# A change to a kernel

A Trainium2 kernel in raw Bass. Each change is traced through the code before it is run; then its result is given, and at the end why.

## The inputs

From the reference program:

~~~python
kernel_name = 'mk_vit_tower_d1_tok_img1024_r4_64fd41'
~~~

The reference program's inputs, by name, type and shape:

~~~text
x: float32 [4, 5, 128, 128]
L0_tok_W: float32 [320, 256]
L0_tok_gamma: float32 [256]
L0_attn_ln_w: float32 [256]
L0_attn_ln_b: float32 [256]
L0_attn_W_qkv: float32 [256, 768]
L0_attn_b_qkv: float32 [768]
L0_attn_W_proj: float32 [256, 256]
L0_attn_b_proj: float32 [256]
L0_ffn_router_w: float32 [256, 8]
L0_ffn_w_in: float32 [8, 256, 256]
L0_ffn_b_in: float32 [8, 256]
L0_ffn_w_out: float32 [8, 256, 256]
L0_ffn_b_out: float32 [8, 256]
~~~

## The kernel

This version passes the check below. Parts that the changes do not touch are left out, as marked.

~~~python
from contextlib import ExitStack
import concourse.bass as bass
from concourse import mybir
F32 = mybir.dt.float32
F32R = mybir.dt.float32r
BF16 = mybir.dt.bfloat16
U32 = mybir.dt.uint32
ALU = mybir.AluOpType
ACT = mybir.ActivationFunctionType
AX = mybir.AxisListType.X
P = 128
B, N, D, H, DH, E = 4, 256, 256, 16, 16, 8
NT = N // P
NC = D // P
KF = 107
NF = 3
EPS = 1e-5
SCALE = DH ** -0.5
Q_PIECE = [0, 0, 1, 1, 0, 2]
K_PIECE = [0, 1, 0, 1, 2, 0]
SLOTS = len(Q_PIECE)
MROW = SLOTS * DH
KSC = MROW + 3
BY_SWDGE = ((1, 0), (1, 2), (1, 5))
G = 4
def build(nc, xT, w_tok, w_attn, w_in, w_out, columns, row_params, b_out, out):
    with ExitStack() as ctx:
        def sb(name, shape, dt=F32):
            return ctx.enter_context(nc.sbuf_tensor(name, shape, dt))
        def sem(name):
            return ctx.enter_context(nc.semaphore(name))
        bank = [ctx.enter_context(nc.psum_tensor(f"bank{i}", [P, 512], F32)) for i in range(8)]
        ps_s, ps_t, ps_l1 = bank[0:2], bank[2:4], bank[4:6]
        ps_l2, ps_x = bank[6], bank[7]
        cols = sb("cols", [P, P + E + 2 * NC + 4 + E * NC])
        at = [0]
        def columns_of(n):
            at[0] += n
            return cols[:, at[0] - n:at[0]]
        ident, iota, lnw, lnb, bqk = (columns_of(n) for n in (P, E, NC, NC, 4))
        bin_ = columns_of(E * NC).rearrange("p (e c) -> p e c", c=NC)
# ... lines 42 to 54 left out
        OV, OP, OR = 4 * P, 4 * P + D, 4 * P + 2 * D
# ... lines 56 to 66 left out
        def part(a):
            used[0] += a * D
            return stage_o[:, used[0] - a * D:used[0]].rearrange("p (a n) -> p a n", a=a)
        oT, weighted = part(G), part(NT)
        acc, g = [part(NT), part(NT)], [part(NC), part(NC)]
# ... lines 72 to 118 left out
        s_lgmax, s_gate, s_gateT, s_accini, s_acc = sem("s_lgmax"), sem("s_gate"), sem("s_gateT"), sem("s_accini"), sem("s_acc")
# ... lines 120 to 125 left out
        s_wahi, s_wihi, s_wohi = sem("s_wahi"), sem("s_wihi"), sem("s_wohi")
        s_znT, s_p0, s_qkf, s_exp = sem("s_znT"), sem("s_p0"), sem("s_qkf"), sem("s_exp")
        s_oT, s_othi, s_x2hi, s_lgT, s_ex = sem("s_oT"), sem("s_othi"), sem("s_x2hi"), sem("s_lgT"), sem("s_ex")
        s_mrow, s_identb, s_warm = sem("s_mrow"), sem("s_identb"), sem("s_warm")
        s_gelu, s_ghi, s_weighted = sem("s_gelu"), sem("s_ghi"), sem("s_weighted")
        pool_own, s_ones, s_nhalf, s_rstd = sem("pool_own"), sem("s_ones"), sem("s_nhalf"), sem("s_rstd")
        s_wilo, s_wolo, s_glo = sem("s_wilo"), sem("s_wolo"), sem("s_glo")
        s_rem, s_p1, s_p2 = ([sem(f"s_{n}{i}") for i in range(2)] for n in ("rem", "p1_", "p2_"))
        def stacked(images):
            return 16 * (2 * SLOTS * images - len(BY_SWDGE))
        out_v = out.rearrange("b (t p) d -> b p t d", p=P)
        def half(bk, i):
            return bk[:, i * N:(i + 1) * N]
        def both(bk):
            return bk[:, :].rearrange("p (t n) -> p t n", n=N)
        def two(i):
            return slice(2 * i, 2 * i + 2)
        def ps_tok(b):
            return ps_l2 if b == 1 else ps_x
        def ps_qk(b, i):
            return {(0, 1): ps_l1[0], (1, 0): ps_l2}.get((b, i), ps_x)
        def ps_v(b):
            return {0: ps_l1[1], 1: ps_l2}.get(b, ps_x)
        def ps_pv(b, i):
            return (ps_s if b else ps_l1)[i]
        def ps_expert(b, e):
            return ps_x if b == B - 1 and e % 2 else ps_l2
        ps_last = [ps_x, ps_s[0]]
        def slot(st, s):
            return st[s * DH:(s + 1) * DH, :, :].rearrange("d (h m) n -> d h (m n)", m=2)
        block = ctx.enter_context(nc.Block())
        @block.sync
        def _(sp):
            def load_x(b):
                if b >= 1:
                    sp.wait_ge(s_xlo, b)
                sp.dma_start(x_raw[:], xT[:, :, b * N:(b + 1) * N]).then_inc(d_x, 16)
            def stack(b):
                if b >= 1:
                    sp.wait_ge(s_ST, H * b)
                for i, (st, table) in enumerate(((q_st, Q_PIECE), (k_st, K_PIECE))):
                    for pc in range(3):
                        if pc == 0:
                            sp.wait_ge(s_p0, 2 * b + i + 1)
                        else:
                            sp.wait_ge((s_p1, s_p2)[pc - 1][i], b + 1)
                        for s in range(SLOTS):
                            if table[s] == pc and not (b == 0 and (i, s) in BY_SWDGE):
                                sp.dma_start(slot(st, s), piece[pc][:, two(i), :]).then_inc(d_stack, 16)
            def max_rows(b, hh):
                sp.wait_ge(s_mrow, 2 * b + hh + 1)
                sp.dma_start(q_st[MROW:KSC, hh * 8:hh * 8 + 8, :], m_row[:]).then_inc(d_m[hh], 16)
            sp.dma_start(wt_raw, w_tok).then_inc(d_wt, 16)
            load_x(0)
# ... lines 180 to 202 left out
        def _(pool):
            n_own = [0]
            def link(ins):
                n_own[0] += 1
                ins.then_inc(pool_own, 1)
                pool.wait_ge(pool_own, n_own[0])
            def rsqrt(k):
                pool.wait_ge(s_mv, k + 1)
                link(pool.tensor_scalar(var_eps[:], mv[:, :, 1], EPS, None, ALU.add))
                pool.tensor_tensor(rstd[:], var_eps[:], nhalf[:], ALU.pow).then_inc(s_rstd, 1)
            def g_low(b, e):
                k = E * b + e
                pool.wait_ge(s_gelu, k + 1)
                pool.wait_ge(s_ghi, k + 1)
                if k >= 2:
                    pool.wait_ge(s_l2, k - 1)
                pool.tensor_tensor(g_lo[e % 2][:], g[e % 2][:], g_hi[e % 2][:].bitcast(F32), ALU.subtract).then_inc(s_glo, 1)
            def add_weighted(b, e):
                n_weighted[0] += 1
                pool.wait_ge(s_weighted, n_weighted[0])
                if e == 0:
                    pool.wait_ge(s_accini, b + 1)
                else:
                    pool.wait_ge(s_acc, E * b + e)
                pool.tensor_tensor(acc[b % 2][:], weighted[:], acc[b % 2][:], ALU.add).then_inc(s_acc, 1)
            def wi_low(experts, last=False):
                ins = pool.tensor_tensor(wi_lo[:, experts], wi_raw[:, experts], wi_hi[:, experts].bitcast(F32), ALU.subtract)
                if last:
                    ins.then_inc(s_wilo, 1)
            def wo_low():
                pool.tensor_tensor(wo_lo[:], wo_raw, wo_hi[:].bitcast(F32), ALU.subtract).then_inc(s_wolo, 1)
            n_weighted = [0]
            pool.memset(nhalf[:], -0.5).then_inc(s_nhalf, 1)
            pool.wait_ge(s_nhalf, 1)
            pool.memset(v_aug[:, :, :, DH:2 * DH], 1.0).then_inc(s_ones, 1)
            pool.wait_ge(s_ones, 1)
            pool.memset(k_st[MROW:KSC, :, :], 1.0).then_inc(s_ones, 1)
            pool.wait_ge(s_ones, 2)
            for i in range(3):
                rsqrt(ln_index(0, i))
            pool.wait_ge(s_wihi, 1)
            wi_low(slice(0, 4))
            rsqrt(ln_index(1, 0))
            for i, s in BY_SWDGE:
                pc = (Q_PIECE, K_PIECE)[i][s]
                if pc == 0:
                    pool.wait_ge(s_p0, i + 1)
                else:
                    pool.wait_ge((s_p1, s_p2)[pc - 1][i], 1)
                pool.dma_start(slot((q_st, k_st)[i], s), piece[pc][:, two(i), :]).then_inc(d_stack_pool, 16)
            rsqrt(ln_index(1, 1))
            rsqrt(ln_index(1, 2))
            wi_low(slice(4, E), last=True)
            pool.wait_ge(s_wohi, 1)
            wo_low()
            for t in range(B + 1):
                now, front, moe = t < B, 1 <= t < B - 1, t >= 1
                if moe:
                    g_low(t - 1, 0)
                if t >= 2:
                    add_weighted(t - 2, 7)
                if moe:
                    g_low(t - 1, 1)
                    add_weighted(t - 1, 0)
                    g_low(t - 1, 2)
                    add_weighted(t - 1, 1)
                    g_low(t - 1, 3)
                if front:
                    for i in range(3):
                        rsqrt(ln_index(t + 1, i))
                if moe:
                    g_low(t - 1, 4)
                    g_low(t - 1, 5)
                if now:
                    rsqrt(ln_index(t, 3))
                if moe:
                    g_low(t - 1, 6)
                if moe and now:
                    g_low(t - 1, 7)
        @block.scalar
        def _(act):
            act.dma_start(cols[:], columns).then_inc(d_cols, 16)
            act.dma_start(rowp[:], row_params.partition_broadcast(P)).then_inc(d_rowp, 16)
            act.dma_start(bo[:], b_out).then_inc(d_bo, 16)
            def znT_out(b):
                act.wait_ge(s_znTp, b + 1)
                if b == 0:
                    act.wait_ge(d_cols, 16)
                if b >= 1:
                    act.wait_ge(s_znlo, b)
                    act.wait_ge(s_znhi, b)
                act.activation(znT[:, 0, :], half(ps_tok(b), 0), ACT.Identity, bias=lnb[:, 0:1], scale=lnw[:, 0:1])
                act.activation(znT[:, 1, :], half(ps_tok(b), 1), ACT.Identity, bias=lnb[:, 1:2],
                               scale=lnw[:, 1:2]).then_inc(s_znT, 1)
            def qk_out(b, i):
# ... lines 298 to 301 left out
                for m in range(2):
                    last = act.activation(piece[0][:, 2 * i + m, :], half(ps_qk(b, i), m), ACT.Identity,
                                          bias=bqk[:, 2 * i + m:2 * i + m + 1])
                last.then_inc(s_p0, 1)
                for m in range(2):
                    last = act.activation(qk[:, 2 * i + m, :], half(ps_qk(b, i), m), ACT.Identity,
                                          bias=bqk[:, 2 * i + m:2 * i + m + 1])
                last.then_inc(s_qkf, 1)
            n_warm = [0]
            def load_table(func):
                if n_warm[0]:
                    act.wait_ge(s_warm, n_warm[0])
                else:
                    act.wait_ge(s_nhalf, 1)
                n_warm[0] += 1
                act.activation(warm[:], nhalf[:, 0:1], func).then_inc(s_warm, 1)
            def max_rows_out(b, hh):
                k = 2 * b + hh
                act.wait_ge(s_mT, k + 1)
                if k >= 1:
                    act.wait_ge(d_m[(k - 1) % 2], 16 * ((k - 1) // 2 + 1))
                act.activation(m_row[:], ps_x[0:3 * H // 2, 0:N], ACT.Copy).then_inc(s_mrow, 1)
            def exp(b, h):
                act.wait_ge(s_ST, H * b + h + 1)
                if b == 0 and h == 0:
                    act.wait_ge(s_wilo, 1)
                if H * b + h >= 2 * G:
                    act.wait_ge(s_pv, (H * b + h - 2 * G) // G + 1)
                act.activation(probs[:, h % (2 * G), :, :], both(ps_t[h % 2]), ACT.Exp, scale=SCALE).then_inc(s_exp, 1)
            def o_out(b):
                act.wait_ge(s_pv, G * (b + 1))
                if b == 0:
                    act.wait_ge(s_wolo, 1)
                if b >= 1:
                    act.wait_ge(s_onTp, b)
                for i in range(2):
                    last = act.activation(oT[:, 2 * i:2 * i + 2, :], both(ps_pv(b, i)), ACT.Copy)
                last.then_inc(s_oT, 1)
            def oT_high(b):
                act.wait_ge(s_onTp, b + 1)
                if b >= 1:
                    act.wait_ge(s_proj, b)
                act.activation(oT_hi[:], both(ps_s[0]), ACT.Copy).then_inc(s_othi, 1)
            def x2T_high(b):
                act.wait_ge(s_x2Tp, b + 1)
                if b >= 2:
                    act.wait_ge(s_l1, E * (b - 1))
                act.activation(x2T_hi[b % 2][:], both(ps_t[0]), ACT.Copy).then_inc(s_x2hi, 1)
            def logits(b):
                act.wait_ge(s_lgTp, b + 1)
                if b >= 1:
                    act.wait_ge(s_lgp, b)
                act.activation(lgT, ps_t[1][0:E, 0:N], ACT.Copy).then_inc(s_lgT, 1)
            def logits_exp(b):
                act.wait_ge(s_lgmax, b + 1)
                for tt in range(NT):
                    last = act.activation(ex[:, tt, :], ps_t[0][:, tt * E:(tt + 1) * E], ACT.Exp, bias=lg_max[:, tt:tt + 1])
                last.then_inc(s_ex, 1)
            def gelu(b, e):
                k = E * b + e
                act.wait_ge(s_l1, k + 1)
                if k >= 2:
                    act.wait_ge(s_glo, k - 1)
                for hc in range(NC):
                    last = act.activation(g[e % 2][:, hc, :], half(ps_l1[e % 2], hc), ACT.Gelu_apprx_tanh,
                                          bias=bin_[:, e, hc:hc + 1])
                last.then_inc(s_gelu, 1)
                act.wait_ge(s_gelu, k + 1)
                if k >= 2:
                    act.wait_ge(s_l2, k - 1)
                act.activation(g_hi[e % 2][:], g[e % 2][:], ACT.Copy).then_inc(s_ghi, 1)
            def weigh(b, e):
                act.wait_ge(s_l2, E * b + e + 1)
                if e == 0:
                    act.wait_ge(s_gate, b + 1)
                if b > 0 or e > 0:
                    act.wait_ge(s_acc, E * b + e)
                for tt in range(NT):
                    last = act.activation(weighted[:, tt, :], half(ps_expert(b, e), tt), ACT.Copy,
                                          scale=gate[b % 2][:, tt, e:e + 1])
                last.then_inc(s_weighted, 1)
            act.wait_ge(d_wa, 16)
            act.activation(wa_hi[:, :, 0:OR + E], wa_raw, ACT.Copy).then_inc(s_wahi, 1)
            act.wait_ge(d_wi, 16)
            act.activation(wi_hi[:], wi_raw, ACT.Copy).then_inc(s_wihi, 1)
            act.wait_ge(d_cols, 16)
            act.activation(ident_b[:], ident, ACT.Copy).then_inc(s_identb, 1)
            znT_out(0)
            act.wait_ge(d_wo, 16)
            act.activation(wo_hi[:], wo_raw, ACT.Copy).then_inc(s_wohi, 1)
            qk_out(0, 0)
            qk_out(0, 1)
            for t in range(B + 1):
                now, front, moe = t < B, 1 <= t < B - 1, t >= 1
                if t == 0:
                    znT_out(1)
                if moe:
                    gelu(t - 1, 0)
                if t >= 2:
                    weigh(t - 2, 7)
                if moe:
                    gelu(t - 1, 1)
                    weigh(t - 1, 0)
                if now:
                    max_rows_out(t, 0)
                if moe:
                    gelu(t - 1, 2)
                    weigh(t - 1, 1)
                    gelu(t - 1, 3)
                if moe and now:
                    load_table(ACT.Exp)
                if now:
                    for h in range(H):
                        exp(t, h)
                        if h == (1 if t else 3):
                            max_rows_out(t, 1)
                if moe and now:
                    load_table(ACT.Gelu_apprx_tanh)
                if now:
                    o_out(t)
                if moe:
                    gelu(t - 1, 4)
                if front:
                    znT_out(t + 1)
                if now:
                    oT_high(t)
                if moe:
                    gelu(t - 1, 5)
                if front:
                    qk_out(t + 1, 0)
                if moe:
                    gelu(t - 1, 6)
                if front:
                    qk_out(t + 1, 1)
                if now:
                    x2T_high(t)
                if moe:
                    gelu(t - 1, 7)
                if moe and now:
                    load_table(ACT.Exp)
                if now:
                    logits(t)
                    logits_exp(t)
                    load_table(ACT.Gelu_apprx_tanh)
        @block.vector
        def _(dve):
            n_own = [0]
            def link(ins):
                n_own[0] += 1
                ins.then_inc(dve_own, 1)
                dve.wait_ge(dve_own, n_own[0])
            def moments(src, k, meanwhile=None):
                for tt in range(NT):
                    ins = dve.bn_stats(stats[:, tt, :], src[:, tt, :])
                link(ins)
                if k >= 1:
                    dve.wait_ge(s_rstd, k)
                for tt in range(NT):
                    ins = dve.bn_aggr(mv[:, tt, :], stats[:, tt, :])
                ins.then_inc(s_mv, 1)
                if meanwhile:
                    meanwhile()
                dve.wait_ge(s_rstd, k + 1)
            def normed(dst, src):
                for tt in range(NT):
                    ins = dve.tensor_scalar(dst[:, tt, :], src[:, tt, :], mv[:, tt, 0:1], rstd[:, tt:tt + 1],
                                            ALU.subtract, ALU.mult)
                return ins
            def split_x(b):
                dve.wait_ge(d_x, 16 * (b + 1))
                if b >= 1:
                    dve.wait_ge(s_tok, b)
                link(dve.tensor_copy(x_hi[:], x_raw[:]))
                dve.tensor_tensor(x_lo[:], x_raw[:], x_hi[:].bitcast(F32), ALU.subtract).then_inc(s_xlo, 1)
            def wa_low(cols_, chunk):
                dve.wait_ge(s_wahi, 1)
                dve.tensor_tensor(wa_lo[:, chunk, cols_], wa_raw[:, chunk, cols_], wa_hi[:, chunk, cols_].bitcast(F32),
                                  ALU.subtract).then_inc(s_wa, 1)
            def first_norm(b, meanwhile=None):
                dve.wait_ge(s_tok, b + 1)
                tok = both(ps_tok(b))
                moments(tok, ln_index(b, 0), meanwhile)
                link(normed(z, tok))
                if b == 0:
                    dve.wait_ge(d_rowp, 16)
                for tt in range(NT):
                    ins = dve.tensor_tensor(h0[:, tt, :], z[:, tt, :], gam, ALU.mult)
                link(ins)
            def later_norms(b, meanwhile=(None, None)):
                moments(h0, ln_index(b, 1), meanwhile[0])
                link(normed(z, h0))
                moments(z, ln_index(b, 2), meanwhile[1])
                if b >= 1:
                    dve.wait_ge(s_znTp, b)
                if b >= 2:
                    dve.wait_ge(s_x2Tp, b - 1)
                normed(zn, z).then_inc(s_zn, 1)
            def residual(b):
                dve.wait_ge(s_zn, b + 1)
                link(dve.tensor_tensor(z[:], z[:], h0[:], ALU.add))
                for tt in range(NT):
                    ins = dve.tensor_tensor(resid[b % 2][:, tt, :], z[:, tt, :], bp, ALU.add)
                ins.then_inc(s_resid, 1)
                dve.wait_ge(s_resid, b + 1)
            def zn_split(b):
                dve.wait_ge(s_znT, b + 1)
                if b >= 1:
                    dve.wait_ge(s_vp, b)
                dve.tensor_copy(znT_hi[:], znT[:]).then_inc(s_znhi, 1)
                dve.wait_ge(s_znhi, b + 1)
                dve.tensor_tensor(znT_lo[:], znT[:], znT_hi[:].bitcast(F32), ALU.subtract).then_inc(s_znlo, 1)
# ... lines 513 to 526 left out
            def second_qk_out(i):
                dve.wait_ge(s_qkp, 2 + i + 1)
                dve.wait_ge(d_stack, stacked(1))
                for dst, done in ((piece[0], s_p0), (qk, s_qkf)):
                    for m in range(2):
                        ins = dve.tensor_scalar(dst[:, 2 * i + m, :], half(ps_qk(1, i), m),
                                                bqk[:, 2 * i + m:2 * i + m + 1], None, ALU.add)
                    ins.then_inc(done, 1)
            def v_out(b):
                dve.wait_ge(s_vp, b + 1)
                if b == 0:
                    dve.wait_ge(s_ones, 2)
                    dve.wait_ge(d_rowp, 16)
                if b >= 1:
                    dve.wait_ge(s_pv, G * b)
                for tt in range(NT):
                    ins = dve.tensor_tensor(v_aug[:, tt, :, 0:DH],
                                            half(ps_v(b), tt).rearrange("p (h d) -> p h d", d=DH),
                                            bv.rearrange("p (h d) -> p h d", d=DH), ALU.add)
                ins.then_inc(s_vaug, 1)
            def head_max(b, h):
                dve.wait_ge(s_S, H * b + h + 1)
                dve.tensor_reduce(neg_max[:, :, h], both(ps_s[h % 2]), AX, ALU.max, negate=True).then_inc(s_max, 1)
            def max_piece(b, hh, i):
                k = 2 * b + hh
                whole, pc = neg_max[:, :, 8 * hh:8 * hh + 8], m_piece[hh]
                if i == 0:
                    dve.wait_ge(s_max, H * b + 8 * hh + 8)
                    if b >= 1:
                        dve.wait_ge(s_mT, k - 1)
                    ins = dve.tensor_copy(pc[:, :, 0, :], whole)
                else:
                    dve.wait_ge(s_mp, 4 * k + i)
                if i == 1:
                    ins = dve.tensor_tensor(m_rem[:], whole, pc[:, :, 0, :], ALU.subtract)
                if i == 2:
                    ins = dve.tensor_copy(pc[:, :, 1, :], m_rem[:])
                if i == 3:
                    ins = dve.tensor_tensor(pc[:, :, 2, :], m_rem[:], pc[:, :, 1, :], ALU.subtract)
                ins.then_inc(s_mp, 1)
            def add_expert(b, e):
                k = E * b + e
                dve.wait_ge(s_l2, k + 1)
                a = acc[b % 2]
                if e == 0:
                    dve.wait_ge(s_accini, b + 1)
                else:
                    dve.wait_ge(s_acc, k)
                for tt in range(NT):
                    ins = dve.scalar_tensor_tensor(out=a[:, tt, :], in0=half(ps_expert(b, e), tt), scalar=gate[b % 2][:, tt, e:e + 1],
                                                   in1=a[:, tt, :], op0=ALU.mult, op1=ALU.add)
                ins.then_inc(s_acc, 1)
            def last_g_low():
                dve.wait_ge(s_ghi, E * B)
                dve.wait_ge(s_l2, E * B - 2)
                dve.tensor_tensor(g_lo[1][:], g[1][:], g_hi[1][:].bitcast(F32), ALU.subtract).then_inc(s_glo_last, 1)
            def last_add():
                dve.wait_ge(s_acc, E * B - 1)
                a = acc[(B - 1) % 2]
                for tt in range(NT):
                    dve.wait_ge(s_l2, E * B + tt)
                    dve.scalar_tensor_tensor(out=a[:, tt, :], in0=half(ps_last[tt], 0),
                                             scalar=gate[(B - 1) % 2][:, tt, E - 1:E], in1=a[:, tt, :],
                                             op0=ALU.mult, op1=ALU.add).then_inc(s_acc, 1)
            def normalise(b):
                dve.wait_ge(s_oTp, b + 1)
                heads = [ps_t[tt][:, :].rearrange("p (h d) -> p h d", d=2 * DH) for tt in range(NT)]
                for tt in range(NT):
                    ins = dve.reciprocal(o_rs[:, tt, :], heads[tt][:, :, DH])
                link(ins)
                for tt in range(NT):
                    ins = dve.tensor_tensor(o_n[:, tt, :].rearrange("p (h d) -> p h d", d=DH), heads[tt][:, :, 0:DH],
                                            o_rs[:, tt, :].unsqueeze(2).to_broadcast([P, H, DH]), ALU.mult)
                ins.then_inc(s_on, 1)
            def oT_low(b):
                dve.wait_ge(s_othi, b + 1)
                dve.tensor_tensor(oT_lo[:], both(ps_s[0]), oT_hi[:].bitcast(F32), ALU.subtract).then_inc(s_otlo, 1)
            def attn_out(b, meanwhile):
                h1 = acc[b % 2]
                dve.wait_ge(s_proj, b + 1)
                if b >= 2:
                    dve.wait_ge(d_out, 16 * (b - 1))
                dve.tensor_tensor(h1[:], both(ps_s[1]), resid[b % 2][:], ALU.add).then_inc(s_h1, 1)
                dve.wait_ge(s_h1, b + 1)
                moments(h1, ln_index(b, 3), meanwhile)
                dve.wait_ge(s_znTp, min(b + 2, B))
                if b >= 1:
                    dve.wait_ge(s_x2Tp, b)
                normed(x2, h1).then_inc(s_x2, 1)
            def x2T_low(b):
                dve.wait_ge(s_x2hi, b + 1)
                dve.tensor_tensor(x2T_lo[b % 2][:], both(ps_t[0]), x2T_hi[b % 2][:].bitcast(F32),
                                  ALU.subtract).then_inc(s_x2lo, 1)
            def logits_max(b):
                dve.wait_ge(s_lgp, b + 1)
                lg = ps_t[0][:, 0:NT * E].rearrange("p (t e) -> p t e", e=E)
                dve.tensor_reduce(lg_max[:], lg, AX, ALU.max, negate=True).then_inc(s_lgmax, 1)
# ... lines 624 to 643 left out
            def gates_transposed(b):
                dve.wait_ge(s_gTp, b + 1)
                dve.tensor_copy(gateT, ps_t[1][0:E, 0:N]).then_inc(s_gateT, 1)
            def first_acc(b):
                dve.wait_ge(s_bo, b + 1)
                dve.tensor_tensor(acc[b % 2][:], both(ps_t[0]), acc[b % 2][:], ALU.add).then_inc(s_accini, 1)
# ... lines 650 to 656 left out
            link(dve.memset(wa_hi[:, :, OR + E:OR + P].bitcast(F32), 0.0))
            link(dve.memset(wa_lo[:, :, OR + E:OR + P].bitcast(F32), 0.0))
            first_norm(0, lambda: wa_low(slice(0, OV), slice(0, 1)))
            later_norms(0, (lambda: wa_low(slice(0, OV), slice(1, 2)), lambda: split_x(1)))
            residual(0)
            wa_low(slice(OV, OR + E), slice(0, NC))
            zn_split(0)
            first_norm(1)
            pieces(0, 0)
            pieces(0, 1)
            v_out(0)
            later_norms(1, (None, lambda: (head_max(0, 0), head_max(0, 1))))
            for t in range(B + 1):
                now, front, moe = t < B, 1 <= t < B - 1, t >= 1
                def heads(h, t=t):
                    if t == 1:
                        h = h + 8 if h < 8 else H
                    if t < B and h < H:
                        head_max(t, h)
                        head_max(t, h + 1)
                if t == 1:
                    for i in range(4):
                        max_piece(1, 0, i)
                if t:
                    heads(0)
                heads(2)
                if moe:
                    gates_transposed(t - 1)
                heads(4)
                if moe:
                    first_acc(t - 1)
                heads(6)
                for i in range(4):
                    if now and t != 1:
                        max_piece(t, 0, i)
                    if t < B and t != 1:
                        head_max(t, 8 + i)
                heads(12)
                heads(14)
                if now:
                    for i in range(4):
                        max_piece(t, 1, i)
                if moe:
                    add_expert(t - 1, 2)
                if front:
                    first_norm(t + 1)
                    later_norms(t + 1)
                    residual(t + 1)
                if t == 0:
                    zn_split(1)
                    residual(1)
                    for i in range(2):
                        second_qk_out(i)
                        pieces(1, i)
                if t + 2 < B:
                    split_x(t + 2)
                if t == 0:
                    v_out(1)
                if now:
                    normalise(t)
                if moe:
                    add_expert(t - 1, 3)
                if front:
                    zn_split(t + 1)
                if now:
                    oT_low(t)
                if moe:
                    add_expert(t - 1, 4)
                if now:
                    attn_out(t, (lambda b=t + 1: pieces(b, 0)) if front else (lambda: head_max(1, 0)) if t == 0 else None)
                if t == 0:
                    head_max(1, 1)
                if moe:
                    add_expert(t - 1, 5)
                if front:
                    pieces(t + 1, 1)
# ... lines 733 to 737 left out
                if moe and now:
                    add_expert(t - 1, 6)
                if front:
                    v_out(t + 1)
# ... lines 742 to 750 left out
            last_g_low()
            add_expert(B - 1, 6)
            last_add()
        @block.tensor
        def _(pe):
            def product(o, pairs):
                for i, (w, x) in enumerate(pairs):
                    mm = pe.matmul(o, w, x, start=(i == 0), stop=(i == len(pairs) - 1))
                return mm
            def three(w_hi, w_lo, x_hi_, x_lo_):
                return [(w_hi, x_hi_), (w_lo, x_hi_), (w_hi, x_lo_)]
            def tok(b):
                if b == 0:
                    pe.wait_ge(s_half, 2)
                else:
                    pe.wait_ge(s_xlo, b + 1)
                if b >= 2:
                    pe.wait_ge(s_mrow, 2 * b)
                for tt in range(NT):
                    c = slice(tt * P, (tt + 1) * P)
                    for i, (x, w) in enumerate(((x_hi, wt_hi), (x_hi, wt_lo), (x_lo, wt_hi))):
# ... lines 772 to 775 left out
                        for c3 in range(NF):
                            mm = pe.matmul(half(ps_tok(b), tt), x[:, c3, c], w[:, c3, :],
                                           start=(i + c3 == 0), stop=(i == 2 and c3 == NF - 1))
                mm.then_inc(s_tok, 1)
            def zn_transposes(b):
                pe.wait_ge(s_zn, b + 1)
                if b == 0:
                    pe.wait_ge(d_cols, 16)
                for c in range(NC):
                    for tt in range(NT):
                        mm = pe.transpose(ps_tok(b)[:, c * N + tt * P:c * N + (tt + 1) * P],
                                          zn[:, tt, c * P:(c + 1) * P], ident)
                mm.then_inc(s_znTp, 1)
            def qk_product(b, i):
                if i == 0:
                    pe.wait_ge(s_znhi, b + 1)
                    pe.wait_ge(s_znlo, b + 1)
                    if b == 0:
                        pe.wait_ge(s_wa, 2)
                elif b == 1:
                    pe.wait_ge(s_mrow, 2)
                elif b >= 2:
                    pe.wait_ge(s_qkf, 2 * b + 1)
                for m in range(2):
                    cs = slice((2 * i + m) * P, (2 * i + m + 1) * P)
                    mm = product(half(ps_qk(b, i), m), [
                        pr for c in range(NC)
                        for pr in three(wa_hi[:, c, cs], wa_lo[:, c, cs], znT_hi[:, c, :], znT_lo[:, c, :])])
                mm.then_inc(s_qkp, 1)
            def v_product(b):
# ... lines 806 to 811 left out
                for tt in range(NT):
                    t_ = slice(tt * P, (tt + 1) * P)
                    mm = product(half(ps_v(b), tt), [
                        pr for c in range(NC)
                        for pr in three(znT_hi[:, c, t_], znT_lo[:, c, t_], wa_hi[:, c, OV:OP], wa_lo[:, c, OV:OP])])
                mm.then_inc(s_vp, 1)
            def scores(b, h):
                if h == 0:
                    pe.wait_ge(d_stack, stacked(b + 1))
                    if b == 0:
                        pe.wait_ge(d_stack_pool, 16 * len(BY_SWDGE))
                    if b >= 1:
                        pe.wait_ge(s_h1, b)
                if H * b + h >= 2:
                    pe.wait_ge(s_max, H * b + h - 1)
                for tt in range(NT):
                    mm = pe.matmul(half(ps_s[h % 2], tt), q_st[0:MROW, h, tt * P:(tt + 1) * P],
                                   k_st[0:MROW, h, :], start=True, stop=True)
                mm.then_inc(s_S, 1)
            def max_transposes(b, hh):
# ... lines 832 to 834 left out
                if hh == 1:
                    pe.wait_ge(s_mrow, 2 * b + 1)
                elif b < 2:
                    pe.wait_ge(s_qkf, 3 * b + 1)
                else:
                    pe.wait_ge(s_vaug, b + 1)
                for tt in range(NT):
                    mm = pe.matmul(ps_x[0:3 * H // 2, tt * P:(tt + 1) * P],
                                   m_piece[hh][:, tt, :, :].rearrange("p r h -> p (r h)"), ident_b[:],
                                   start=True, stop=True)
                mm.then_inc(s_mT, 1)
            def scores_t(b, h):
# ... lines 847 to 854 left out
                for tt in range(NT):
                    mm = pe.matmul(half(ps_t[h % 2], tt), k_st[0:KSC, h, tt * P:(tt + 1) * P],
                                   q_st[0:KSC, h, :], start=True, stop=True)
                mm.then_inc(s_ST, 1)
            def pv(b, gr):
                pe.wait_ge(s_exp, H * b + G * (gr + 1))
                if gr == 0:
                    pe.wait_ge(s_vaug, b + 1)
                    if b == 0:
                        pe.wait_ge(s_qkf, 2)
                    else:
                        pe.wait_ge(s_max, H * (b + 1))
                for tt in range(NT):
# ... lines 868 to 873 left out
            def o_transposes(b):
                pe.wait_ge(s_oT, b + 1)
                pe.wait_ge(s_exp, H * (b + 1))
                for tt in range(NT):
                    for gr in range(G):
                        mm = pe.transpose(ps_t[tt][:, gr * P:(gr + 1) * P], oT[:, gr, tt * P:(tt + 1) * P], ident)
                mm.then_inc(s_oTp, 1)
            def on_transposes(b):
                pe.wait_ge(s_on, b + 1)
                for c in range(NC):
                    for tt in range(NT):
                        mm = pe.transpose(ps_s[0][:, c * N + tt * P:c * N + (tt + 1) * P],
                                          o_n[:, tt, c * P:(c + 1) * P], ident)
                mm.then_inc(s_onTp, 1)
            def projection(b):
                pe.wait_ge(s_othi, b + 1)
                pe.wait_ge(s_otlo, b + 1)
                for tt in range(NT):
                    t_ = slice(tt * P, (tt + 1) * P)
                    mm = product(half(ps_s[1], tt), [
                        pr for c in range(NC)
                        for pr in three(oT_hi[:, c, t_], oT_lo[:, c, t_], wa_hi[:, c, OP:OR], wa_lo[:, c, OP:OR])])
                mm.then_inc(s_proj, 1)
            def x2_transposes(b):
                pe.wait_ge(s_x2, b + 1)
                for c in range(NC):
                    for tt in range(NT):
                        mm = pe.transpose(ps_t[0][:, c * N + tt * P:c * N + (tt + 1) * P],
                                          x2[:, tt, c * P:(c + 1) * P], ident)
                mm.then_inc(s_x2Tp, 1)
            def router(b):
                pe.wait_ge(s_x2hi, b + 1)
                pe.wait_ge(s_x2lo, b + 1)
                rt = slice(OR, OR + P)
                product(ps_t[1][:, 0:N], [
                    pr for c in range(NC)
                    for pr in three(wa_hi[:, c, rt], wa_lo[:, c, rt], x2T_hi[b % 2][:, c, :], x2T_lo[b % 2][:, c, :])
                ]).then_inc(s_lgTp, 1)
            def logits_transposes(b):
                pe.wait_ge(s_lgT, b + 1)
                for tt in range(NT):
                    mm = pe.transpose(ps_t[0][:, tt * E:(tt + 1) * E], lgT[:, tt * P:(tt + 1) * P], ident[0:E, 0:E])
                mm.then_inc(s_lgp, 1)
            def gate_transposes(b):
                pe.wait_ge(s_gate, b + 1)
                for tt in range(NT):
                    mm = pe.transpose(ps_t[1][0:E, tt * P:(tt + 1) * P], gate[b % 2][:, tt, :], ident)
                mm.then_inc(s_gTp, 1)
            def b_out_product(b):
                pe.wait_ge(s_gateT, b + 1)
                if b == 0:
                    pe.wait_ge(d_bo, 16)
                for tt in range(NT):
                    mm = pe.matmul(half(ps_t[0], tt), gateT[:, tt * P:(tt + 1) * P], bo[:], start=True, stop=True)
                mm.then_inc(s_bo, 1)
            def layer1(b, e):
                k = E * b + e
                if k == 0:
                    pe.wait_ge(s_wilo, 1)
                    pe.wait_ge(s_oT, 1)
                if k >= 2:
                    pe.wait_ge(s_gelu, k - 1)
                for hc in range(NC):
                    hs = slice(hc * P, (hc + 1) * P)
                    mm = product(half(ps_l1[e % 2], hc), [
                        pr for c in range(NC)
                        for pr in three(wi_hi[:, e, c, hs], wi_lo[:, e, c, hs],
                                        x2T_hi[b % 2][:, c, :], x2T_lo[b % 2][:, c, :])])
                mm.then_inc(s_l1, 1)
            def layer2(b, e):
                k = E * b + e
                pe.wait_ge(s_ghi, k + 1)
                if k == 0:
                    pe.wait_ge(s_wolo, 1)
                    pe.wait_ge(s_vaug, 2)
                last = k == E * B - 1
                pending = k - 2 if b == B - 1 and e >= 2 else k - 1
                if pending >= 0:
                    if pending % E in BY_POOL:
                        pe.wait_ge(s_weighted, weighted_before(pending) + 1)
                    else:
                        pe.wait_ge(s_acc, pending + 1)
                for tt in range(NT):
                    t_ = slice(tt * P, (tt + 1) * P)
                    o = half(ps_last[tt], 0) if last else half(ps_expert(b, e), tt)
                    for i, (hc, w) in enumerate([(hc, w) for w in (wo_hi, wo_lo) for hc in range(NC)]):
                        pe.matmul(o, g_hi[e % 2][:, hc, t_], w[:, e, hc, :], start=(i == 0), stop=False)
                    if last:
                        pe.wait_ge(s_glo_last, 1)
                    else:
                        pe.wait_ge(s_glo, k + 1)
                    for hc in range(NC):
                        mm = pe.matmul(o, g_lo[e % 2][:, hc, t_], wo_hi[:, e, hc, :], start=False, stop=(hc == NC - 1))
                    if last or tt == NT - 1:
                        mm.then_inc(s_l2, 1)
            tok(0)
            zn_transposes(0)
            tok(1)
            qk_product(0, 0)
            qk_product(0, 1)
            v_product(0)
            for t in range(B + 1):
                now, front, moe = t < B, 1 <= t < B - 1, t >= 1
                def heads(h, t=t):
                    if t == 1:
                        h = h + 8 if h < 8 else H
                    if t < B and h < H:
                        scores(t, h)
                        scores(t, h + 1)
                if t != 1:
                    heads(0)
                if t >= 2:
                    layer1(t - 1, 0)
                    layer1(t - 1, 1)
                if t == 1:
                    heads(0)
                    max_transposes(1, 0)
                    layer2(0, 0)
                heads(2)
                if t == 0:
                    zn_transposes(1)
                if t == 1:
                    layer1(0, 2)
                if moe:
                    gate_transposes(t - 1)
                heads(4)
                if moe:
                    b_out_product(t - 1)
                heads(6)
                if t >= 2:
                    layer2(t - 1, 0)
                heads(8)
                if t >= 2:
                    layer1(t - 1, 2)
                heads(10)
                if moe:
                    layer2(t - 1, 1)
                if now and t != 1:
                    max_transposes(t, 0)
                heads(12)
                if moe:
                    layer1(t - 1, 3)
                heads(14)
                if moe and not now:
                    layer2(t - 1, 2)
                if now:
                    for pair in range(H // 2):
                        scores_t(t, 2 * pair)
                        scores_t(t, 2 * pair + 1)
                        if pair == 0 and moe:
                            layer2(t - 1, 2)
                        if pair == (0 if t else 1):
                            max_transposes(t, 1)
                        if pair == 0 and moe:
                            layer1(t - 1, 4)
                        if pair == 1 and front:
                            tok(t + 1)
                        if pair in (2, 4) and t == 0:
                            qk_product(1, (2, 4).index(pair))
                        if pair == 4 and moe:
                            layer1(t - 1, 5)
                        if pair in (3, 5, 7):
                            pv(t, pair // 2 - 1)
                    pv(t, G - 1)
                    if t == 0:
                        v_product(1)
                if moe and not now:
                    layer1(t - 1, 4)
                if moe:
                    layer2(t - 1, 3)
                if moe and not now:
                    layer1(t - 1, 5)
                if now:
                    o_transposes(t)
                if front:
                    zn_transposes(t + 1)
                if moe:
                    layer1(t - 1, 6)
                if now:
                    on_transposes(t)
                if moe:
                    layer2(t - 1, 4)
                if front:
                    qk_product(t + 1, 0)
                if now:
                    projection(t)
                if moe and not now:
                    layer1(t - 1, 7)
                if moe:
                    layer2(t - 1, 5)
                if front:
                    qk_product(t + 1, 1)
                if moe and now:
                    layer1(t - 1, 7)
                if t == 0:
                    scores(1, 0)
                    scores(1, 1)
                if now:
                    x2_transposes(t)
                if t == 0:
                    scores(1, 2)
                    scores(1, 3)
                if front:
                    v_product(t + 1)
                if moe and now:
                    layer2(t - 1, 6)
                if now:
                    router(t)
                if t == 0:
                    scores(1, 4)
                if now:
                    logits_transposes(t)
                if t == 0:
                    layer1(0, 0)
                    scores(1, 5)
                    scores(1, 6)
                    layer1(0, 1)
                    scores(1, 7)
                if moe and not now:
                    layer2(t - 1, 6)
                if moe:
                    layer2(t - 1, 7)
BY_POOL = (0, 1, 7)
def weighted_before(k):
    return sum(j % E in BY_POOL for j in range(k))
def ln_index(b, i):
    if i < 3:
        return i if b == 0 else 3 + 4 * (b - 1) + i
    return 3 + 4 * b + (3 if b + 1 < B else 0)
def kernel(x, L0_tok_W, L0_tok_gamma, L0_attn_ln_w, L0_attn_ln_b, L0_attn_W_qkv, L0_attn_b_qkv,
           L0_attn_W_proj, L0_attn_b_proj, L0_ffn_router_w, L0_ffn_w_in, L0_ffn_b_in, L0_ffn_w_out,
           L0_ffn_b_out):
    import numpy as np
    import concourse.bacc as bacc
    from concourse.bass_utils import run_bass_kernel_spmd
    f = lambda a: np.asarray(a)
    patches = f(x).reshape(B, 5, 16, 8, 16, 8).transpose(1, 3, 5, 0, 2, 4).reshape(320, B * N)
    def chunks(a):
        padded = np.zeros((KF * NF, a.shape[1]), a.dtype)
        padded[:320] = a
        return padded.reshape(NF, KF, -1).transpose(1, 0, 2)
    def rows(a):
        return a.reshape(NC, P, -1).transpose(1, 0, 2)
    wqkv, bqkv = f(L0_attn_W_qkv), f(L0_attn_b_qkv)
    order = lambda a: a.reshape(-1, 2, 8, 2, DH).transpose(0, 1, 3, 4, 2)
    f32 = np.float32
    arrays = {
        "xT": chunks(patches),
        "w_tok": chunks(f(L0_tok_W)),
        "w_attn": np.concatenate([rows(order(wqkv[:, :2 * D]).reshape(D, 4 * P)), rows(wqkv[:, 2 * D:]),
                                  rows(f(L0_attn_W_proj)), rows(f(L0_ffn_router_w))], 2).reshape(P, -1),
        "w_in": f(L0_ffn_w_in).reshape(E, NC, P, D).transpose(2, 0, 1, 3).reshape(P, -1),
        "w_out": f(L0_ffn_w_out).reshape(E, NC, P, D).transpose(2, 0, 1, 3),
        "columns": np.concatenate([
            np.eye(P, dtype=f32), np.tile(np.arange(E, dtype=f32), (P, 1)),
# ... lines 1129 to 1133 left out
    }
    nc = bacc.Bacc("TRN2", target_bir_lowering=False, num_devices=1)
    ins, args = {}, []
    for name, a in arrays.items():
        ins[name + "_dram"] = np.ascontiguousarray(a)
        args.append(nc.dram_tensor(name + "_dram", a.shape, mybir.dt.from_np(a.dtype), kind="ExternalInput").ap())
    args.append(nc.dram_tensor("out_dram", (B, N, D), F32, kind="ExternalOutput").ap())
    build(nc, *args)
    r = run_bass_kernel_spmd(nc, [ins], core_ids=[0])
    return r.results[0]["out_dram"]
~~~

## The check

Each version is built for the chip and then run in the instruction-level simulator with its race detector on. The run must end, and the outputs must be finite and agree with the reference within bounds. A version can fail by a data race, a semaphore race, a deadlock, NaN or inf, wrong values, a read of memory that it has not written, or a refusal by the build. The simulator fills memory that was never written with NaN and refuses most reads of bytes that still belong to an earlier tile. The race detector takes semaphore waits and drains, with what follows from them, as order. Queue order serves between TensorE's matmuls and transposes, except in the row-tile case below; on another engine it does not order a compute instruction's write after an earlier compute instruction's read, whatever the distance. It also counts as data races, when nothing orders them, two engines on one PSUM bank and 32-partition quadrant, reads included; two matmuls from different row tiles of one tiling mode into one bank and quadrant; and two Pool instructions in which different Q7 cores both read or both write the same 16 partitions, the cores being counted from each operand's start partition. A wait on an engine's compute instruction covers its earlier compute instructions. Most reads of SBUF or PSUM bytes last written under another tensor's name are refused, padding included.

## Change 1, to the kernel above

~~~diff
--- before.py
+++ after.py
@@ -150,6 +150,8 @@
             return (ps_s if b else ps_l1)[i]
         def ps_expert(b, e):
             return ps_x if b == B - 1 and e % 2 else ps_l2
+        def ps_hidden(b, e):
+            return (*ps_l1, ps_s[1])[e % 3] if b == B - 1 else ps_l1[e % 2]
         ps_last = [ps_x, ps_s[0]]
         def slot(st, s):
             return st[s * DH:(s + 1) * DH, :, :].rearrange("d (h m) n -> d h (m n)", m=2)
@@ -259,13 +261,15 @@
                 now, front, moe = t < B, 1 <= t < B - 1, t >= 1
                 if moe:
                     g_low(t - 1, 0)
-                if t >= 2:
+                if 2 <= t < B:
                     add_weighted(t - 2, 7)
                 if moe:
                     g_low(t - 1, 1)
-                    add_weighted(t - 1, 0)
+                    if now:
+                        add_weighted(t - 1, 0)
                     g_low(t - 1, 2)
-                    add_weighted(t - 1, 1)
+                    if now:
+                        add_weighted(t - 1, 1)
                     g_low(t - 1, 3)
                 if front:
                     for i in range(3):
@@ -363,7 +367,7 @@
                 if k >= 2:
                     act.wait_ge(s_glo, k - 1)
                 for hc in range(NC):
-                    last = act.activation(g[e % 2][:, hc, :], half(ps_l1[e % 2], hc), ACT.Gelu_apprx_tanh,
+                    last = act.activation(g[e % 2][:, hc, :], half(ps_hidden(b, e), hc), ACT.Gelu_apprx_tanh,
                                           bias=bin_[:, e, hc:hc + 1])
                 last.then_inc(s_gelu, 1)
                 act.wait_ge(s_gelu, k + 1)
@@ -397,16 +401,18 @@
                     znT_out(1)
                 if moe:
                     gelu(t - 1, 0)
-                if t >= 2:
+                if 2 <= t < B:
                     weigh(t - 2, 7)
                 if moe:
                     gelu(t - 1, 1)
+                if moe and now:
                     weigh(t - 1, 0)
                 if now:
                     max_rows_out(t, 0)
                 if moe:
                     gelu(t - 1, 2)
-                    weigh(t - 1, 1)
+                    if now:
+                        weigh(t - 1, 1)
                     gelu(t - 1, 3)
                 if moe and now:
                     load_table(ACT.Exp)
@@ -437,10 +443,10 @@
                     x2T_high(t)
                 if moe:
                     gelu(t - 1, 7)
-                if moe and now:
-                    load_table(ACT.Exp)
                 if now:
                     logits(t)
+                    if moe:
+                        load_table(ACT.Exp)
                     logits_exp(t)
                     load_table(ACT.Gelu_apprx_tanh)
         @block.vector
@@ -680,6 +686,8 @@
                 if t:
                     heads(0)
                 heads(2)
+                if t == B:
+                    add_expert(t - 2, 7)
                 if moe:
                     gates_transposed(t - 1)
                 heads(4)
@@ -696,6 +704,9 @@
                 if now:
                     for i in range(4):
                         max_piece(t, 1, i)
+                if moe and not now:
+                    add_expert(t - 1, 0)
+                    add_expert(t - 1, 1)
                 if moe:
                     add_expert(t - 1, 2)
                 if front:
@@ -931,11 +942,13 @@
                 if k == 0:
                     pe.wait_ge(s_wilo, 1)
                     pe.wait_ge(s_oT, 1)
-                if k >= 2:
+                if b == B - 1 and e >= 2:
+                    pe.wait_ge(s_gelu, k - 2)
+                elif k >= 2:
                     pe.wait_ge(s_gelu, k - 1)
                 for hc in range(NC):
                     hs = slice(hc * P, (hc + 1) * P)
-                    mm = product(half(ps_l1[e % 2], hc), [
+                    mm = product(half(ps_hidden(b, e), hc), [
                         pr for c in range(NC)
                         for pr in three(wi_hi[:, e, c, hs], wi_lo[:, e, c, hs],
                                         x2T_hi[b % 2][:, c, :], x2T_lo[b % 2][:, c, :])])
@@ -948,8 +961,8 @@
                     pe.wait_ge(s_vaug, 2)
                 last = k == E * B - 1
                 pending = k - 2 if b == B - 1 and e >= 2 else k - 1
-                if pending >= 0:
-                    if pending % E in BY_POOL:
+                if pending >= 0 and not (b == B - 1 and e == 1):
+                    if by_pool(pending):
                         pe.wait_ge(s_weighted, weighted_before(pending) + 1)
                     else:
                         pe.wait_ge(s_acc, pending + 1)
@@ -996,6 +1009,8 @@
                     layer1(0, 2)
                 if moe:
                     gate_transposes(t - 1)
+                if t == B:
+                    layer1(t - 1, 2)
                 heads(4)
                 if moe:
                     b_out_product(t - 1)
@@ -1003,7 +1018,7 @@
                 if t >= 2:
                     layer2(t - 1, 0)
                 heads(8)
-                if t >= 2:
+                if 2 <= t < B:
                     layer1(t - 1, 2)
                 heads(10)
                 if moe:
@@ -1094,8 +1109,10 @@
                 if moe:
                     layer2(t - 1, 7)
 BY_POOL = (0, 1, 7)
+def by_pool(k):
+    return k % E in BY_POOL and k < E * (B - 1) - 1
 def weighted_before(k):
-    return sum(j % E in BY_POOL for j in range(k))
+    return sum(by_pool(j) for j in range(k))
 def ln_index(b, i):
     if i < 3:
         return i if b == 0 else 3 + 4 * (b - 1) + i
~~~

### Trace

1. The hunks, in order.
- New `ps_hidden(b, e)`: for b = 3 it picks bank4, bank5, bank1 by e % 3. Otherwise it is `ps_l1[e % 2]`.
- Pool loop: `add_weighted(2,7)`, `(3,0)`, `(3,1)` vanish at t = 4. This touches `acc`, `s_weighted`, `s_acc`.
- `gelu`: reads `ps_hidden`.
- ACT loop: `weigh(2,7)`, `(3,0)`, `(3,1)` vanish.
- ACT tail: `load_table(ACT.Exp)` moves behind `logits`. This touches `warm`, `s_warm`.
- DVE: `add_expert(2,7)` is placed before `gates_transposed(3)`; `add_expert(3,0)` and `(3,1)` before `(3,2)`.
- `layer1`: wait becomes `k - 2` for b = 3, e >= 2; output is `ps_hidden`.
- `layer2`: the pending wait is dropped for k = 25; `by_pool` chooses the semaphore.
- PE loop: `layer1(3,2)` moves before `b_out_product(3)`.
- `by_pool(k)` also needs k < 23; `weighted_before` sums it.

2. `ps_hidden` rotation. For b = 3 the banks for k = 24..31 are 4, 5, 1, 4, 5, 1, 4, 5. k = 24 waits `s_gelu` >= 23, so gelu 22, the last reader of bank4, is done. k = 25 waits 24, so gelu 23 has left bank5. k = 27 waits 25, so gelu 24 has left bank4. k = 28 waits 26 for gelu 25 on bank5; k = 29 waits 27 for gelu 26 on bank1; k = 30 waits 28 for gelu 27; k = 31 waits 29 for gelu 28. Each reuse distance is three and each wait is exactly the needed count.

3. Can `layer1(3,2)` write bank1 while an older user still reads it? Its `s_gelu` >= 24 counts gelu 23, which itself reads bank5, not bank1. Older users at b = 3 are `head_max`, `o_out(3)` reading `ps_pv(3,1)` = `ps_s[1]`, and `attn_out(3)` reading `both(ps_s[1])`. `o_transposes(3)` waits `s_oT` >= 4, which covers the ACT reads. `x2_transposes(3)` waits `pe.wait_ge(s_x2, b + 1)`, and DVE raises that after `dve.wait_ge(s_h1, b + 1)`. Both precede t = 4 on PE, so bank1 is free. `ps_last[1]` is bank0, so `layer2(3,7)` never meets a gelu on bank1. Two halves of a bank are completed one after the other, each with its own `start`, so clearing the bank's written bits hurts no open sum.

4. Gelu side. `gelu(3,2)`, k = 26: `s_l1` >= 27, then `s_glo` >= 25 before overwriting `g[0]`. `g_low(3,0)` itself waited `s_ghi` >= 25, so ACT's earlier read of `g[0]` is also covered. Writing `g_hi[0]` waits `s_l2` >= 25. None of this used the removed `weigh` waits. Pool's `g_lo[0]` at k = 26 waits `s_l2` >= 25 on its own.

5. Count of `s_weighted`. Remaining `weigh` calls are k = 0, 1, 7, 8, 9, 15, 16, 17, matching `add_weighted`: t = 2 does (0,7), t = 3 does (1,7), and (t-1,0), (t-1,1) for t = 1..3. Eight each. `by_pool` is true for exactly those k. `weighted_before` below 23 gives the old values. No orphan wait.

6. `add_expert(2,7)`, k = 23: waits `s_l2` >= 24 and `s_acc` >= 23. The 24th `s_l2` comes from `layer2(2,7)`, last on PE at t = 3; its `s_glo` >= 24 comes from Pool's `g_low(2,7)` at t = 3. The 23rd `s_acc` is DVE's own `add_expert(2,6)` at t = 3. It reads `ps_l2` and `gate[0]`, and updates `acc[0]` through a waited chain. `gate[0]` belongs to b = 2, and DVE has passed `s_gTp` >= 3, which follows `s_gate` >= 3. Its tensors in PSUM and SBUF are legal for DVE, with only one tensor input in PSUM, as the Trainium skill's PSUM page requires.

7. Does that placement lock? PE at t = 4: `layer1(3,0)`, `layer1(3,1)`, `gate_transposes(3)`, `layer1(3,2)`, `b_out_product(3)`, `layer2(3,0)`. `b_out_product` waits `s_gateT` >= 4, after `add_expert(2,7)` on DVE; that needs only PE work of t = 3. `layer1(3,2)` needs gelu 23, also from t = 3. No cycle.

8. `layer2(3,0)`, k = 24: pending 23, `by_pool(23)` is false, so `s_acc` >= 24. That is the DVE read of `ps_l2` finishing. `layer2(3,1)`, k = 25, now has no pending wait and writes `ps_x`, bank7. Could ACT or DVE still read bank7? `max_rows_out(3,1)` sits before `exp(3,2)` on ACT, and `pv(3,3)` waits `s_exp` >= 64, which covers it. `v_out(3)` raises `s_vaug` to 4, waited by `pv(3,0)`. `znT_out(3)` and the q/k evacuations belong to t = 2. Bank7 is free. The expert 0 result is in bank6, untouched by k = 25.

9. `add_expert(3,0)`: `s_l2` >= 25, `s_accini` >= 4, then `s_acc` becomes 25. Is `gate[1]` visible on DVE? The gate-writing lines are left out, but `gate_transposes(3)` waits `s_gate` >= 4 and DVE waits `s_gTp` >= 4, so their signalled work is ordered before. `acc[1]` from `first_acc(3)` is covered by `s_accini`. `add_expert(3,1)`: `s_l2` >= 26, `s_acc` >= 25, raising 26. `(3,2)` waits `s_acc` >= 26. Increments 23 to 26 all come from DVE, with a wait or program order between them, so no other increment can satisfy these waits early.

10. Tail on PE. k = 26 waits `s_acc` >= 25 before reusing bank6; DVE provides it after `layer2(3,0)`. k = 27 waits 26 before reusing bank7. k = 28 waits 27, k = 29 waits 28, k = 30 waits 29, k = 31 waits 30. DVE reaches `add_expert(3,5)`, raising 30, before `last_g_low`. That one waits `s_ghi` >= 32 and `s_l2` >= 30. ACT's `g_hi` at k = 31 also needs `s_l2` >= 30, given by `layer2(3,5)`, which PE issues after `layer1(3,7)`. `layer1(3,7)` waits only `s_gelu` >= 29. `gelu(3,4)`, k = 28, needs `s_l2` >= 27, from `layer2(3,2)`, issued before `layer1(3,4)`. `gelu(3,5)` needs 28 from `layer2(3,3)`; `gelu(3,6)` needs 29 from `layer2(3,4)`, which precedes `layer1(3,7)`. No cycle.

11. Pool after the removals at t = 4 has only `g_low(3,0..6)`. Each waits gelu, high part and `s_l2` >= k - 1, and signals `s_glo` to 31. PE's k = 31 uses `s_glo_last`. Nothing waited on the missing Pool adds except through `s_acc`, which DVE now raises.

12. Table load: `load_table` waits `s_warm` for its own previous write of `warm` and still precedes `logits_exp`. `logits` is a Copy, which the Trainium skill's ScalarE page says every table set carries. At t = 0 no Exp load stood there before either.

13. The output DMA's waits are in left-out lines. The totals and order of `s_acc` are unchanged (24 after batch 2), so a wait by count holds the same meaning; the printed lines show no conflict.

14. Weighing. No step leaves an open fault. The riskiest new access is `layer1(3,2)` writing bank1; it is closed by `pe.wait_ge(s_x2, b + 1)` behind DVE's `s_h1` wait. Next is `layer2(3,1)` on bank7 without its pending wait, closed by `s_exp` and `s_vaug` in `pv(3)`. The forecast is a pass.

Verdict before the run: it passes the check (chance of passing: 90 in 100).

### Result

The version passed the check.

## Why change 1 passed

A near version failed with a semaphore race:

~~~text
SemaphoreRace: DVE (I-1795) increments semaphore 133:s_acc from 24 to 25 and is not ordered after SP (I-157)'s wait for it >= 24, which can be met by Pool (I-370) (incremented it to 24) and also by this update: on hardware the wait may pass after either.
~~~

From that version to this one:

~~~diff
--- before.py
+++ after.py
@@ -150,5 +150,5 @@
             return (ps_s if b else ps_l1)[i]
         def ps_expert(b, e):
-            return ps_x if E * b + e >= SPARE_X and e % 2 else ps_l2
+            return ps_x if b == B - 1 and e % 2 else ps_l2
         def ps_hidden(b, e):
             return (*ps_l1, ps_s[1])[e % 3] if b == B - 1 else ps_l1[e % 2]
@@ -262,5 +262,5 @@
                 if moe:
                     g_low(t - 1, 0)
-                if t >= 2:
+                if 2 <= t < B:
                     add_weighted(t - 2, 7)
                 if moe:
@@ -402,10 +402,10 @@
                 if moe:
                     gelu(t - 1, 0)
-                if t >= 2:
+                if 2 <= t < B:
                     weigh(t - 2, 7)
                 if moe:
                     gelu(t - 1, 1)
-                    if now:
-                        weigh(t - 1, 0)
+                if moe and now:
+                    weigh(t - 1, 0)
                 if now:
                     max_rows_out(t, 0)
@@ -687,4 +687,6 @@
                     heads(0)
                 heads(2)
+                if t == B:
+                    add_expert(t - 2, 7)
                 if moe:
                     gates_transposed(t - 1)
@@ -959,6 +961,6 @@
                     pe.wait_ge(s_vaug, 2)
                 last = k == E * B - 1
-                pending = k - 2 if k > SPARE_X else k - 1
-                if pending >= 0 and k != SPARE_X:
+                pending = k - 2 if b == B - 1 and e >= 2 else k - 1
+                if pending >= 0 and not (b == B - 1 and e == 1):
                     if by_pool(pending):
                         pe.wait_ge(s_weighted, weighted_before(pending) + 1)
@@ -1082,6 +1084,4 @@
                     scores(1, 0)
                     scores(1, 1)
-                if False:
-                    layer2(t - 1, 6)
                 if now:
                     x2_transposes(t)
@@ -1109,8 +1109,7 @@
                 if moe:
                     layer2(t - 1, 7)
-SPARE_X = E * (B - 2) + 3
 BY_POOL = (0, 1, 7)
 def by_pool(k):
-    return k % E in BY_POOL and k < E * (B - 1)
+    return k % E in BY_POOL and k < E * (B - 1) - 1
 def weighted_before(k):
     return sum(by_pool(j) for j in range(k))
~~~

The weakest place is the point where `s_acc` goes from 24 to 25. The change moves the last batch's first two adds from Pool to DVE, so `add_expert(3, 0)` makes the 25th increment. A wait on SP for 24, in lines left out (likely for batch 2's output), is not ordered before that increment.

In the near version `if t >= 2:` kept `add_weighted(2, 7)` on Pool, and `k < E * (B - 1)` kept k = 23 a Pool expert. Pool made 24 and DVE made 25. The message names exactly these: SP's wait for 24 "can be met by Pool (I-370)" and also by DVE's update. `add_expert(3, 0)` has `e == 0`, so it waits for `s_l2` and `s_accini` and not for `s_acc`; the message reports that its increment is not ordered after SP's wait.

Here `if t == B: add_expert(t - 2, 7)` puts 24 on DVE too, with `if 2 <= t < B:` on Pool and ACT and `k < E * (B - 1) - 1` in `by_pool`. Increments 23 to 26 are then all DVE's, so a wait met by 25 also covers 24. The rule comes from the message and the check's statement that a wait on an engine's compute instruction covers its earlier compute instructions.

The kernel before the change was protected because Pool made both 24 and 25, as it still does at 8/9 and 16/17.

The trace in hindsight. The forecast was right. Step 9 came nearest to deciding it: "Increments 23 to 26 all come from DVE". It applied this to the waits of DVE's own adds, not to SP's.

Step 13 is right that the totals and order of the counts are unchanged, but its inference "so a wait by count holds the same meaning" is false. Increments 24, 25 and 26 moved from Pool to DVE, and the near version has the same totals yet fails. Whether 25 is ordered after 24, or after the wait, decides. That step rested on left-out lines.

Step 2 is false in "Each reuse distance is three": k = 24 and 25 follow k = 22 and 23, a distance of two. Its wait counts are right.

The pass settles the checker's view of bank1, bank7 and the tail's possible deadlock. It settles nothing about a chip.

To carry over. When adds that raise a shared counting semaphore move to another engine, look at each threshold some third engine waits for. Check that the next increment is ordered after the increments that the wait counts, as it is when the same engine makes them, or that it is ordered after that wait; unchanged totals do not show this.
